# A change to a kernel

A Trainium2 kernel in Tile for eight cores. Each change is traced through the code before it is run; then its result is given, and at the end why.

## The inputs

From the reference program:

~~~python
kernel_name = 'mk_sandwich_d1_jaxref_r4_856e08'
~~~

The reference program's inputs, by name, type and shape, before any split over the cores:

~~~text
L0_attn_hidden_states: bfloat16 [4, 1024, 512]
L0_attn_W_in: bfloat16 [512, 2048]
L0_attn_b_in: bfloat16 [2048]
L0_attn_conv_w: bfloat16 [4, 1024]
L0_attn_conv_b: bfloat16 [1024]
L0_attn_W_x: bfloat16 [1024, 160]
L0_attn_W_dt: bfloat16 [128, 1024]
L0_attn_b_dt: bfloat16 [1024]
L0_attn_W_out: bfloat16 [1024, 512]
L0_attn_b_out: bfloat16 [512]
L0_attn_a_log: bfloat16 [1024, 16]
L0_attn_d_param: bfloat16 [1024]
L0_ffn_SU_ug: bfloat16 [512]
L0_ffn_SU_dp: bfloat16 [2048]
L0_ffn_Wscale_ug: bfloat16 [4096]
L0_ffn_Wscale_dp: bfloat16 [512]
L0_ffn_W_up: bfloat16 [2048, 512]
L0_ffn_W_gate: bfloat16 [2048, 512]
L0_ffn_W_down: bfloat16 [512, 2048]
~~~

## The kernel

This version passes the check below.

~~~python
import numpy as np
import ml_dtypes
from concourse import mybir
import concourse.bass as bass
AF = mybir.ActivationFunctionType
ALU = mybir.AluOpType
BF = mybir.dt.bfloat16
F32 = mybir.dt.float32
G = [list(range(8))]
W8 = ("core_a", "core_b", "hbm")
EPS = 1e-5
def input_shard_spec():
    return {
        "L0_attn_conv_w": (None, W8),
        "L0_attn_conv_b": (W8,),
        "L0_attn_W_x": (W8, None),
        "L0_attn_W_dt": (None, W8),
        "L0_attn_b_dt": (W8,),
        "L0_attn_a_log": (W8, None),
        "L0_attn_d_param": (W8,),
        "L0_ffn_W_up": (W8, None),
        "L0_ffn_W_gate": (W8, None),
        "L0_ffn_W_down": (W8, None),
        "L0_ffn_Wscale_dp": (W8,),
    }
def _had(n):
    h = np.array([[1.0]], dtype=np.float32)
    while h.shape[0] < n:
        h = np.block([[h, h], [h, -h]])
    return h
def kernel(tc, ins, outs):
    nc = tc.nc
    out = outs[0]
    I = {k.split("_", 2)[2]: v for k, v in ins.items()}
    x = I["hidden_states"]
    consts = np.zeros((128, 384), dtype=np.float32)
    consts[:, 0:128] = np.eye(128)
    consts[:, 128:256] = _had(128)
    consts[np.arange(128), 256 + np.arange(128) % 64] = 1.0
    consts[:, 320:384] = -consts[:, 256:320]
    table = nc.inline_tensor(consts.astype(ml_dtypes.bfloat16), name="consts")
    H4 = _had(4)
    H16 = _had(16)
    pid = nc.sync.partition_id()
    from contextlib import ExitStack
    with ExitStack() as es:
        cp = es.enter_context(tc.sbuf_pool(name="cp", bufs=1))
        wp = es.enter_context(tc.sbuf_pool(name="wp", bufs=2))
        psm = es.enter_context(tc.psum_pool(name="psm", bufs=2))
        psd = es.enter_context(tc.psum_pool(name="psd", bufs=2))
        psy = es.enter_context(tc.psum_pool(name="psy", bufs=1))
        dp = es.enter_context(tc.tile_pool(name="dp", bufs=2, space=bass.MemoryType.DRAM))
        def misc(name, dt=F32, n=512):
            return psm.tile([128, n], dt, name=name, tag="misc")
        cst = cp.tile([128, 384], BF, name="cst")
        nc.scalar.dma_start(out=cst[:], in_=table[:])
        ident, had, mask = cst[:, 0:128], cst[:, 128:256], cst[:, 256:320]
        xo = cp.tile([128, 4, 512], BF, name="xo")
        for b0, b1 in ((0, 1), (1, 4)):
            for h in range(2):
                nc.sync.dma_start(
                    out=xo[64 * h:64 * h + 64, b0:b1, :],
                    in_=x[b0:b1, bass.ds(pid * 64 + 512 * h, 64), :].rearrange("b q f -> q b f"),
                )
            if b0 == 0:
                wi = cp.tile([128, 4, 256], BF, name="wi")
                bi = cp.tile([128, 2], BF, name="bi")
                for g in range(2):
                    nc.sync.dma_start(
                        out=wi[:, :, 128 * g:128 * g + 128],
                        in_=I["W_in"][:, bass.ds(pid * 128 + 1024 * g, 128)].rearrange("(c p) d -> p c d", p=128),
                    )
                for g in range(2):
                    nc.sync.dma_start(out=bi[:, g:g + 1], in_=I["b_in"][bass.ds(pid * 128 + 1024 * g, 128)].rearrange("(p o) -> p o", o=1))
        wuwd = wp.tile([128, 4096], BF, name="wuwd", tag="og", bufs=1)
        wu = wuwd[:, 0:2048].rearrange("p (i f) -> p i f", i=4)
        wdn = wuwd[0:64, 2048:4096]
        wsd = cp.tile([64, 1], BF, name="wsd")
        nc.scalar.dma_start(out=wdn, in_=I["W_down"][:, :])
        nc.scalar.dma_start(out=wsd[:], in_=I["Wscale_dp"][:].rearrange("(p o) -> p o", o=1))
        vec = cp.tile([128, 7], BF, name="vec")
        nc.scalar.dma_start(out=vec[:, 0:4], in_=I["conv_w"][:, :].rearrange("k d -> d k"))
        for j, k in enumerate(("conv_b", "b_dt", "d_param")):
            nc.scalar.dma_start(out=vec[:, 4 + j:5 + j], in_=I[k][:].rearrange("(p o) -> p o", o=1))
        wx = cp.tile([128, 160], BF, name="wx")
        nc.scalar.dma_start(out=wx[:], in_=I["W_x"][:, :])
        wdt = cp.tile([128, 128], BF, name="wdt")
        nc.sync.dma_start(out=wdt[:], in_=I["W_dt"][:, :])
        alog = cp.tile([128, 16], BF, name="alog")
        nc.sync.dma_start(out=alog[:], in_=I["a_log"][:, :])
        wo = cp.tile([128, 8, 512], BF, name="wo")
        bo = cp.tile([1, 512], BF, name="bo")
        fv = cp.tile([128, 38], BF, name="fv")
        wug = [cp.tile([128, 8, 2, 256], BF, name=f"wug{c}") for c in range(4)]
        def late_loads_1():
            nc.sync.dma_start(out=fv[:, 36:38], in_=I["Wscale_ug"][bass.ds(pid * 256 + 2048, 256)].rearrange("(c p) -> p c", p=128))
            nc.sync.dma_start(out=fv[:, 0:4], in_=I["SU_ug"][:].rearrange("(c p) -> p c", p=128))
            nc.sync.dma_start(out=bo[:], in_=I["b_out"][:].rearrange("(o f) -> o f", o=1))
            for j in range(4):
                nc.sync.dma_start(out=wo[:, 2 * j:2 * j + 2, :], in_=I["W_out"][256 * j:256 * j + 256, :].rearrange("(c p) f -> p c f", p=128))
        def late_loads_2():
            for g, k in enumerate(("W_up", "W_gate")):
                nc.sync.dma_start(out=wu[:, 2 * g:2 * g + 2, :], in_=I[k][:, :].rearrange("(i p) f -> p i f", p=128))
            nc.sync.dma_start(out=fv[:, 4:20], in_=I["SU_dp"][:].rearrange("(c p) -> p c", p=128))
            nc.sync.dma_start(out=fv[:, 20:36], in_=I["Wscale_ug"][0:2048].rearrange("(c p) -> p c", p=128))
        nhalf = cp.tile([128, 4], F32, name="nhalf")
        nc.vector.memset(nhalf[:], -0.5)
        ones = cp.tile([1, 128], BF, name="ones")
        nc.vector.memset(ones[:], 1.0)
        hid = [cp.tile([128, 1027], BF, name=f"hid{i}") for i in range(2)]
        for hh in hid:
            nc.vector.memset(hh[:, 0:3], 0.0)
        pay = cp.tile([128, 256], BF, name="pay")
        nc.vector.memset(pay[:, 128:256], 0.0)
        vecf = cp.tile([128, 7], F32, name="vecf")
        diag = cp.tile([128, 5, 128], BF, name="diag")
        A = cp.tile([128, 16], F32, name="A")
        mean1 = cp.tile([128, 4], F32, name="mean1")
        nmean1 = cp.tile([128, 4], F32, name="nmean1")
        rstd1 = cp.tile([128, 4], F32, name="rstd1")
        S = {}
        W = {}
        def small(name, n=1):
            return wp.tile([128, n], F32, name=name, tag=name)
        def ln1_stats(b0, b1):
            v1 = small("v1", 4)
            for b in range(b0, b1):
                st = small("st", 6)
                mv = small("mv", 2)
                nc.vector.bn_stats(st[:], xo[:, b, :])
                nc.vector.bn_aggr(mv[:], st[:])
                nc.vector.tensor_copy(mean1[:, b:b + 1], mv[:, 0:1])
                nc.vector.tensor_scalar(v1[:, b:b + 1], mv[:, 1:2], EPS, None, ALU.add)
            nc.gpsimd.tensor_tensor(rstd1[:, b0:b1], v1[:, b0:b1], nhalf[:, b0:b1], ALU.pow)
            nc.vector.tensor_scalar(nmean1[:, b0:b1], mean1[:, b0:b1], -1.0, None, ALU.mult)
        def collective(key, outs_, sems=1):
            c = tc.collective(replica_groups=G, shared_outs=[t if isinstance(t, bass.AP) else t[:] for t in outs_], sems=sems, stream=key)
            S[key] = (c, c.__enter__())
            return S[key][1]
        def close(key):
            S.pop(key)[0].__exit__(None, None, None)
        def warm(k):
            pw = misc("pwarm")
            for _ in range(k):
                nc.tensor.matmul(pw[:, 0:384], ident, cst[:], start=True, stop=True)
        def a_norm(b):
            xn = wp.tile([128, 512], BF, name="xn", tag="xn", bufs=1)
            nc.vector.tensor_scalar(xn[:], xo[:, b, :], mean1[:, b:b + 1], rstd1[:, b:b + 1], ALU.subtract, ALU.mult)
            pt = psm.tile([128, 4, 128], BF, name="pt", tag="misc")
            for c in range(4):
                nc.tensor.transpose(pt[:, c, :], xn[:, 128 * c:128 * c + 128], ident)
            xt = wp.tile([128, 4, 128], BF, name="xt", tag="xt", bufs=1)
            nc.scalar.copy(xt[:], pt[:])
            S["xt", b] = xt
        def c1_ready(b):
            if b == 1:
                xg = wug[3][:].rearrange("p r g i -> p (r g i)").rearrange("p (r c q) -> p r c q", r=8, c=4)
            else:
                xg = wp.tile([128, 8, 4, 128], BF, name="xg", tag="xg", bufs=1)[:]
            S["xg", b] = xg
            collective("c1", [xg])
        def c1_go(b):
            cc, xg = S["c1"][1], S["xg", b]
            inc = cc.remote_dma_broadcast_einops(
                xg.rearrange("p r c q -> p r (c q)"), S.pop(("xt", b))[:].rearrange("p c q -> p (c q)"),
                remote_sem=cc.sems[0], repeat="R p f -> S p R f")
            cc.wait_inc(cc.sems[0], inc, acquire=[xg])
            close("c1")
        def a_hid(b):
            hd, xg = hid[b % 2], S["xg", b]
            for h in range(2):
                if h:
                    yield 1
                ph = misc("ph")
                for c in range(4):
                    nc.tensor.matmul(ph[:].rearrange("p (r q) -> p r q", r=8), wi[:, c, 0:128],
                                     xg[:, :, c, 64 * h:64 * h + 64], start=c == 0, stop=c == 3)
                nc.scalar.activation(hd[:, 3 + 512 * h:515 + 512 * h], ph[:], AF.Identity, bias=bi[:, 0:1])
        def a_conv(b):
            hd = hid[b % 2]
            cv = S["cv", b] = wp.tile([128, 8, 2, 64], BF, name="cv", tag="cv")
            pcs = []
            for h in range(2):
                pc = misc("pc")
                for k in range(4):
                    nc.tensor.matmul(pc[:], diag[:, k, :], hd[:, k + 512 * h:k + 512 * h + 512], start=k == 0, stop=k == 3)
                pcs.append(pc)
            yield 1
            for h, pc in enumerate(pcs):
                nc.scalar.activation(cv[:, :, h, :], pc[:].rearrange("p (s q) -> p s q", s=8), AF.Silu, bias=vec[:, 4:5])
        def a_gate(b):
            xg = S.pop(("xg", b))
            sg = S["sg", b] = wp.tile([128, 1024], BF, name="sg", tag="sg")
            for h in range(2):
                pg = misc("pg")
                for c in range(4):
                    nc.tensor.matmul(pg[:].rearrange("p (r q) -> p r q", r=8), wi[:, c, 128:256],
                                     xg[:, :, c, 64 * h:64 * h + 64], start=c == 0, stop=c == 3)
                nc.scalar.activation(sg[:, 512 * h:512 * h + 512], pg[:], AF.Silu, bias=bi[:, 1:2])
        def a_xp(b):
            xp = S["xp", b] = wp.tile([128, 8, 160], BF, name="xp", tag="xp", bufs=1)
            cvr = S["cv", b][:].rearrange("p s h q -> p s (h q)")
            for s0, s1 in ((0, 3), (3, 6), (6, 8)):
                if s0 == 6:
                    yield 1
                pp = misc("pp")
                for s in range(s0, s1):
                    nc.tensor.matmul(pp[:, 160 * (s - s0):160 * (s - s0) + 160], cvr[:, s, :], wx[:], start=True, stop=True)
                nc.scalar.copy(xp[:, s0:s1, :].rearrange("p s f -> p (s f)"), pp[:, 0:160 * (s1 - s0)])
        def c2_ready(b):
            S["xr", b] = wp.tile([128, 8, 160], BF, name="xr", tag="xr", bufs=1)
            collective("c2", [S["xr", b]])
        def c2_go(b):
            cc, xr = S["c2"][1], S["xr", b]
            inc = cc.remote_dma_broadcast_einops(xr[:], S.pop(("xp", b))[:], remote_sem=cc.sems[0], rearrange="R p S f -> S p R f")
            cc.wait_inc(cc.sems[0], inc, acquire=[xr[:]])
            close("c2")
        def a_red(b):
            xr = S.pop(("xr", b))
            pr = misc("pr")
            for r in range(8):
                nc.tensor.matmul(pr[:, 0:128], xr[:, r, 0:128], ident, start=r == 0, stop=r == 7)
            for r in range(8):
                nc.tensor.matmul(pr[0:16, 128:256], xr[:, r, 144:160], ident, start=r == 0, stop=r == 7)
            for r in range(8):
                nc.tensor.matmul(pr[:, 256:272], ident, xr[:, r, 128:144], start=r == 0, stop=r == 7)
            yield 1
            nc.scalar.copy(pay[:, 0:128], pr[:, 0:128])
            nc.scalar.copy(pay[0:16, 128:256], pr[0:16, 128:256])
            yield 1
            bd = S["bd", b] = wp.tile([128, 16, 64], BF, name="bd", tag="xp", bufs=1)
            nc.vector.tensor_tensor(bd[:], pr[:, 256:272, None].to_broadcast([128, 16, 64]),
                                    mask[:, None, :].to_broadcast([128, 16, 64]), ALU.mult)
        def c3a_ready(b):
            S["pyg", b] = wp.tile([128, 8, 256], BF, name="pyg", tag="pyg", bufs=1)
            collective("c3a", [S["pyg", b]])
        def c3a_go(b):
            cc, pyg = S["c3a"][1], S["pyg", b]
            inc = cc.remote_dma_broadcast_einops(pyg[:], pay[:], remote_sem=cc.sems[0], repeat="R p f -> S p R f")
            cc.wait_inc(cc.sems[0], inc, acquire=[pyg[:]])
            close("c3a")
        def c3b_ready(b, j0=0, j1=2):
            S["bdg", b] = S.get(("bdg", b), []) + [wp.tile([128, 8, 8, 64], BF, name="bdg", tag="bdg", bufs=3) for _ in range(j0, j1)]
            collective("c3b", S["bdg", b][j0:j1])
        def c3b_go(b, j0=0, j1=2):
            cc, bdg, bd = S["c3b"][1], S["bdg", b], S["bd", b]
            inc = 0
            for j in range(j0, j1):
                inc += cc.remote_dma_broadcast_einops(
                    bdg[j][:].rearrange("p r n t -> p r (n t)"), bd[:, 8 * j:8 * j + 8, :].rearrange("p n t -> p (n t)"),
                    remote_sem=cc.sems[0], repeat="R p f -> S p R f")
            cc.wait_inc(cc.sems[0], inc, acquire=[t[:] for t in bdg[j0:j1]])
            close("c3b")
        def a_cd(b):
            pyg = S["pyg", b]
            cd = S["cd", b] = dp.tile([16, 1024], BF, name="cd", tag="cd")
            for h in range(2):
                nc.sync.dma_start(
                    out=cd[:, 512 * h:512 * h + 512].rearrange("n (r q) -> n r q", r=8),
                    in_=pyg[0:16, :, 128 + 64 * h:192 + 64 * h])
        def a_cb(b, j):
            t = S["cb", b, j] = wp.tile([128, 2, 1024], BF, name="cb", tag="cb", bufs=4)
            nc.sync.dma_start(
                out=t[:].rearrange("p n t -> p (n t)"),
                in_=S["cd", b][2 * j:2 * j + 2, :].rearrange("n t -> (n t)").rearrange("(o f) -> o f", o=1).to_broadcast([128, 2048]))
        def a_delta(b):
            pyg = S["pyg", b]
            dl = S["dl", b] = wp.tile([128, 1024], F32, name="dl", tag="dl")
            for h in range(2):
                pd = misc("pd")
                nc.tensor.matmul(pd[:].rearrange("p (r q) -> p r q", r=8), wdt[:], pyg[:, :, 64 * h:64 * h + 64], start=True, stop=True)
                nc.scalar.activation(dl[:, 512 * h:512 * h + 512], pd[:], AF.Softplus, bias=vec[:, 5:6])
        def a_dx(b):
            dx = S["dx", b] = wp.tile([128, 8, 2, 64], BF, name="dx", tag="yg", bufs=1)
            nc.vector.tensor_tensor(dx[:].rearrange("p r h q -> p h r q"), S["dl", b][:].rearrange("p (h r q) -> p h r q", h=2, r=8),
                                    S["cv", b][:].rearrange("p r h q -> p h r q"), ALU.mult)
        def a_dxt(b):
            px = psm.tile([128, 8, 128], BF, name="px", tag="misc")
            dxr = S.pop(("dx", b))[:].rearrange("p r h q -> p r (h q)")
            for r in range(8):
                nc.tensor.transpose(px[:, r, :], dxr[:, r, :], ident)
            dxt = S["dxt", b] = wp.tile([128, 8, 128], BF, name="dxt", tag="dxt")
            if b == 0:
                nc.vector.tensor_copy(dxt[:], px[:])
            else:
                nc.scalar.copy(dxt[:], px[:])
        def p_up_scale():
            wsg = cp.tile([128, 2], F32, name="wsg")
            nc.vector.tensor_scalar(wsg[:], fv[:, 36:38], float(512 ** -0.5), None, ALU.mult)
            for i in range(2):
                nc.vector.tensor_scalar(wu[:, 2 + i, :], wu[:, 2 + i, :], wsg[:, i:i + 1], None, ALU.mult)
        def p_up_t():
            wos = S["wos"] = wp.tile([128, 4, 2, 256], BF, name="wos", tag="act", bufs=1)
            for c in range(4):
                pw = psm.tile([128, 4, 128], BF, name="pw", tag="misc")
                for i in range(4):
                    nc.tensor.transpose(pw[:, i, :], wu[:, i, 128 * c:128 * c + 128], ident)
                nc.scalar.copy(wos[:, c].rearrange("p g i -> p (g i)"), pw[:].rearrange("p i f -> p (i f)"))
                if c == 1:
                    yield 1
        def c6_ready(j):
            collective(f"c6{j % 2}", [wug[j]])
        def c6_go(j):
            cc = S[f"c6{j % 2}"][1]
            inc = cc.remote_dma_broadcast_einops(
                wug[j][:].rearrange("p r g i -> p r (g i)"), S["wos"][:, j].rearrange("p g i -> p (g i)"),
                remote_sem=cc.sems[0], repeat="R p f -> S p R f")
            cc.wait_inc(cc.sems[0], inc, acquire=[wug[j][:]])
            close(f"c6{j % 2}")
            if j == 3:
                S.pop("wos")
        def p_dn_scale():
            wsf = cp.tile([64, 1], F32, name="wsf")
            nc.vector.tensor_copy(wsf[:], wsd[:])
            nc.vector.tensor_scalar(wdn, wdn, wsf[:, 0:1], None, ALU.mult)
        def p_dn_had(j):
            if j == 0:
                S["bb"] = wp.tile([128, 4, 4, 64], BF, name="bb", tag="fo", bufs=1)
            pw = psm.tile([128, 2, 4, 64], F32, name="pw2", tag="misc")
            for k1 in range(2):
                for c2 in range(4):
                    for c1 in range(4):
                        nc.tensor.matmul(pw[:, k1, c2, :], wdn[:, 128 * (4 * c1 + c2):128 * (4 * c1 + c2) + 128],
                                         cst[0:64, 256:320] if H4[2 * j + k1, c1] > 0 else cst[0:64, 320:384], start=c1 == 0, stop=c1 == 3)
            nc.scalar.copy(S["bb"][:, 2 * j:2 * j + 2].rearrange("p k c o -> p (k c o)"), pw[:].rearrange("p k c o -> p (k c o)"))
        def p_dn_h():
            rsc = cp.tile([128, 16], F32, name="rsc")
            nc.vector.tensor_tensor(rsc[:], fv[:, 4:20], fv[:, 20:36], ALU.mult)
            nc.vector.tensor_scalar(rsc[:], rsc[:], float(2.0 ** -10), None, ALU.mult)
            nhad = wp.tile([128, 512], BF, name="nhad", tag="jk", bufs=1)[:, 0:128]
            nc.vector.tensor_scalar(nhad, had, -1.0, None, ALU.mult)
            yield 1
            wdo = S["wdo"] = wp.tile([128, 16, 64], BF, name="wdo", tag="x1", bufs=2)
            bb = S.pop("bb")
            for h in range(2):
                ph = psm.tile([128, 2, 4, 64], F32, name="phd", tag="misc")
                for k2 in range(2):
                    for c2 in range(4):
                        nc.tensor.matmul(ph[:, k2], had if H4[2 * h + k2, c2] > 0 else nhad, bb[:, :, c2, :], start=c2 == 0, stop=c2 == 3)
                nc.vector.tensor_tensor(wdo[:].rearrange("p (a b) o -> p b a o", a=4)[:, 2 * h:2 * h + 2], ph[:],
                                        rsc[:].rearrange("p (a b) -> p b a", a=4)[:, 2 * h:2 * h + 2, :, None].to_broadcast([128, 2, 4, 64]), ALU.mult)
        def c7_ready():
            W["wdg"] = cp.tile([128, 8, 16, 64], BF, name="wdg")
            collective("c7", [W["wdg"]])
        def c7_go():
            cc, wdg = S["c7"][1], W["wdg"]
            inc = cc.remote_dma_broadcast_einops(
                wdg[:].rearrange("p r c o -> p r (c o)"), S.pop("wdo")[:].rearrange("p c o -> p (c o)"),
                remote_sem=cc.sems[0], repeat="R p f -> S p R f")
            cc.wait_inc(cc.sems[0], inc, acquire=[wdg[:]])
            close("c7")
        def p_hsu():
            suf = cp.tile([128, 8], F32, name="suf")
            nc.vector.tensor_copy(suf[:, 0:4], fv[:, 0:4])
            nc.vector.tensor_scalar(suf[:, 4:8], fv[:, 0:4], -1.0, None, ALU.mult)
            hsu = W["hsu"] = cp.tile([128, 8, 128], BF, name="hsu")
            for j in range(8):
                nc.vector.tensor_scalar(hsu[:, j, :], had, suf[:, j:j + 1], None, ALU.mult)
        ws = cp.tile([128, 8], F32, name="ws")
        def p_wo_sum():
            for j in range(4):
                nc.vector.tensor_reduce(ws[:, 2 * j:2 * j + 2], wo[:, 2 * j:2 * j + 2, :], mybir.AxisListType.X, ALU.add)
        def p_wo():
            nc.vector.tensor_scalar(ws[:], ws[:], 1.0 / 512, None, ALU.mult)
            bs = cp.tile([1, 1], F32, name="bs")
            nc.vector.tensor_reduce(bs[:], bo[:], mybir.AxisListType.X, ALU.add)
            nc.vector.tensor_scalar(bs[:], bs[:], 1.0 / 512, None, ALU.mult)
            nc.vector.tensor_scalar(bo[:], bo[:], bs[:, 0:1], None, ALU.subtract)
            for r in range(8):
                nc.vector.tensor_scalar(wo[:, r, :], wo[:, r, :], ws[:, r:r + 1], None, ALU.subtract)
                if r % 3 == 2:
                    yield 1
        def rstd_of(ss, tag, lag):
            ve = small(tag + "e")
            rs = small(tag + "r")
            if lag:
                yield 1
            nc.vector.tensor_scalar(ve[:], ss[:], 1.0 / 512, EPS, ALU.mult, ALU.add)
            yield 1
            nc.gpsimd.tensor_tensor(rs[:], ve[:], nhalf[:, 0:1], ALU.pow)
            if lag:
                yield 1
            return rs
        def c4_ready(b):
            S["yr", b] = wp.tile([128, 8, 128], BF, name="yr", tag="yr", bufs=1)
            collective("c4", [S["yr", b]])
        def c4_go(b):
            cc, yr = S["c4"][1], S["yr", b]
            inc = cc.remote_dma_broadcast_einops(yr[:], S.pop(("yg", b))[:], remote_sem=cc.sems[0], rearrange="R p S f -> S p R f")
            cc.wait_inc(cc.sems[0], inc, acquire=[yr[:]])
            close("c4")
        def f_mid(b):
            yr = S.pop(("yr", b))
            po = misc("po")
            nc.tensor.matmul(po[:], ones[:], bo[:], start=True, stop=False)
            for r in range(8):
                nc.tensor.matmul(po[:], yr[:, r, :], wo[:, r, :], start=False, stop=r == 7)
                if r == 3:
                    yield 1
            yield 1
            jk = wp.tile([128, 512], BF, name="jk", tag="jk", bufs=1)
            ss = small("ss2")
            nc.scalar.activation(jk[:], po[:], AF.Square, accum_out=ss[:])
            x1 = S["x1", b] = wp.tile([128, 512], F32, name="x1", tag="x1", bufs=2)
            nc.scalar.copy(x1[:], po[:])
            rs2 = yield from rstd_of(ss, "l2", b < 2)
            nc.vector.scalar_tensor_tensor(x1[:], x1[:], rs2[:, 0:1], xo[:, b, :], ALU.mult, ALU.add)
            yield 1
            jk = wp.tile([128, 512], BF, name="jk", tag="jk", bufs=1)
            ss = small("ss3")
            nc.scalar.activation(jk[:], x1[:], AF.Square, bias=nmean1[:, b:b + 1], accum_out=ss[:])
            rs3 = yield from rstd_of(ss, "l3", b < 2)
            xm = wp.tile([128, 512], BF, name="xm", tag="xn", bufs=1)
            nc.vector.tensor_scalar(xm[:], x1[:], mean1[:, b:b + 1], rs3[:, 0:1], ALU.subtract, ALU.mult)
            yield 1
            pt = psm.tile([128, 4, 128], BF, name="pt2", tag="misc")
            for c in range(4):
                nc.tensor.transpose(pt[:, c, :], xm[:, 128 * c:128 * c + 128], ident)
            xt = wp.tile([128, 4, 128], BF, name="xt2", tag="xt", bufs=1)
            nc.scalar.copy(xt[:], pt[:])
            yield 1
            ph = misc("phx")
            for k in range(4):
                for c in range(4):
                    nc.tensor.matmul(ph[:, 128 * k:128 * k + 128], W["hsu"][:, c + (0 if H4[k, c] > 0 else 4), :],
                                     xt[:, c, :], start=c == 0, stop=c == 3)
            hx = S["hx", b] = wp.tile([128, 4, 128], BF, name="hx", tag="hx", bufs=1)
            nc.scalar.copy(hx[:], ph[:].rearrange("p (k q) -> p k q", k=4))
            S["act", b] = wp.tile([128, 16, 128], BF, name="act", tag="act", bufs=1)
        def proj(b, g, grp, pq=None):
            pq = misc("pq") if pq is None else pq
            for j in range(4):
                ch = 4 * grp + j
                for c in range(4):
                    nc.tensor.matmul(pq[:, 128 * j:128 * j + 128],
                                     wug[c][:, ch // 2, g, 128 * (ch % 2):128 * (ch % 2) + 128],
                                     S["hx", b][:, c, :], start=c == 0, stop=c == 3)
            return pq
        def f_gate(b, grp):
            pq = proj(b, 1, grp)
            sf = S["sf", b, grp] = wp.tile([128, 512], BF, name="sf", tag="sf")[:]
            nc.scalar.activation(sf, pq[:], AF.Silu)
        def f_up(b, grp):
            pq = proj(b, 0, grp)
            yield 1
            nc.vector.tensor_tensor(S["act", b][:, 4 * grp:4 * grp + 4, :].rearrange("p c q -> p (c q)"), pq[:],
                                    S.pop(("sf", b, grp)), ALU.mult)
        def f_down(b):
            act = S.pop(("act", b))
            pf = misc("pf")
            for c in range(16):
                nc.tensor.matmul(pf[:].rearrange("p (r o) -> p r o", r=8), act[:, c, :], W["wdg"][:, :, c, :], start=c == 0, stop=c == 15)
                if c % 4 == 3:
                    yield 1
            fo = wp.tile([128, 512], F32, name="fo", tag="fo", bufs=1)
            src = pf
            if b < 3:
                nc.scalar.copy(fo[:], pf[:])
                src = fo
            yield 1
            st = small("st", 6)
            mv = small("mv", 2)
            nc.vector.bn_stats(st[:], src[:])
            nc.vector.bn_aggr(mv[:], st[:])
            ve = small("l4e")
            rs = small("l4r")
            nc.vector.tensor_scalar(ve[:], mv[:, 1:2], EPS, None, ALU.add)
            yield 1
            nc.gpsimd.tensor_tensor(rs[:], ve[:], nhalf[:, 0:1], ALU.pow)
            nc.vector.tensor_scalar(fo[:], src[:], mv[:, 0:1], rs[:, 0:1], ALU.subtract, ALU.mult)
            ob = S["ob", b] = wp.tile([128, 512], BF, name="ob", tag="ob", bufs=1)
            nc.vector.tensor_tensor(ob[:], fo[:], S.pop(("x1", b))[:], ALU.add)
        def c5_ready(b):
            S["og", b] = wp.tile([128, 8, 512], BF, name="og", tag="og", bufs=1)
            collective("c5", [S["og", b]])
        def c5_go(b):
            cc, og = S["c5"][1], S["og", b]
            inc = cc.remote_dma_broadcast_einops(og[:], S.pop(("ob", b))[:], remote_sem=cc.sems[0], repeat="R p f -> S p R f")
            cc.wait_inc(cc.sems[0], inc, acquire=[og[:]])
            close("c5")
        def f_store(b):
            og = S.pop(("og", b))
            for h in range(2):
                nc.sync.dma_start(
                    out=out[b, 512 * h:512 * h + 512, :].rearrange("(r q) f -> q r f", r=8),
                    in_=og[64 * h:64 * h + 64, :, :])
        def s_exp(g):
            b, n = divmod(g, 16)
            da = S["da", g] = wp.tile([128, 1024], F32, name="da", tag="da", bufs=4)
            nc.scalar.activation(da[:], S["dl", b][:], AF.Exp, scale=A[:, n:n + 1])
        def s_dbx(g):
            b, n = divmod(g, 16)
            pb = S["pb", g] = psd.tile([128, 1024], F32, name="pb", tag="pb")
            dxt, bdg = S["dxt", b], S["bdg", b]
            for r in range(8):
                for h in range(2):
                    nc.tensor.matmul(pb[:, 512 * h + 64 * r:512 * h + 64 * r + 64],
                                     dxt[64 * h:64 * h + 64, r, :], bdg[n // 8][64 * h:64 * h + 64, r, n % 8, :], start=True, stop=True)
        def s_scan(g):
            hs = S["hs", g] = wp.tile([128, 1024], BF, name="hs", tag="hs", bufs=3)
            nc.vector.tensor_tensor_scan(hs[:], S.pop(("da", g))[:], S.pop(("pb", g))[:], 0.0, ALU.mult, ALU.add)
        def s_hc(g, eng):
            b, n = divmod(g, 16)
            hc = S["hc", g] = wp.tile([128, 1024], BF, name="hc", tag="hc", bufs=3)
            eng.tensor_tensor(hc[:], S.pop(("hs", g))[:], S["cb", b, n // 2][:, n % 2, :], ALU.mult)
        def s_sum(g):
            b, n = divmod(g, 16)
            if n == 0:
                ya = S["ya"] = psy.tile([128, 1024], F32, name="ya", tag="ya")
                for h in range(2):
                    nc.tensor.matmul(ya[:, 512 * h:512 * h + 512].rearrange("p (s q) -> p s q", s=8), diag[:, 4, :],
                                     S["cv", b][:, :, h, :], start=True, stop=False)
            hc = S.pop(("hc", g))
            for h in range(2):
                nc.tensor.matmul(S["ya"][:, 512 * h:512 * h + 512], ident, hc[:, 512 * h:512 * h + 512], start=False, stop=n == 15)
        def s_yg(b):
            yg = S["yg", b] = wp.tile([128, 8, 128], BF, name="yg", tag="yg", bufs=1)
            nc.vector.tensor_tensor(yg[:].rearrange("p s (h q) -> p h s q", h=2),
                                    S.pop("ya")[:].rearrange("p (h s q) -> p h s q", h=2, s=8),
                                    S["sg", b][:].rearrange("p (h s q) -> p h s q", h=2, s=8), ALU.mult)
        ET = mybir.EngineType
        with tc.manual_schedule(engines={ET.PE, ET.Activation, ET.DVE, ET.Pool, ET.SP}):
            late_loads_1()
            ln1_stats(0, 1)
            a_norm(0)
            c1_ready(0)
            nc.scalar.activation(A[:], alog[:], AF.Exp)
            tiny = cp.tile([128, 1], F32, name="tiny")
            nc.scalar.activation(tiny[:], A[:, 0:1], AF.Silu)
            c1_go(0)
            p_dn_scale()
            p_dn_had(0)
            nc.vector.tensor_copy(vecf[:], vec[:])
            for j in range(5):
                nc.vector.tensor_scalar(diag[:, j, :], ident, vecf[:, (0, 1, 2, 3, 6)[j]:(1, 2, 3, 4, 7)[j]], None, ALU.mult)
            nc.vector.tensor_scalar(A[:], A[:], -1.0, None, ALU.mult)
            ln1_stats(1, 4)
            warm(10)
            list(a_hid(0))
            a_norm(1)
            c1_ready(1)
            c1_go(1)
            late_loads_2()
            c2_ready(0)
            list(a_conv(0))
            list(a_xp(0))
            c2_go(0)
            a_gate(0)
            p_wo_sum()
            hid1 = a_hid(1)
            next(hid1)
            c3a_ready(0)
            red = a_red(0)
            next(red)
            list(red)
            c3a_go(0)
            c3b_ready(0, 0, 1)
            c3b_go(0, 0, 1)
            a_cd(0)
            p_hsu()
            a_delta(0)
            s_exp(0)
            a_dx(0)
            a_dxt(0)
            s_exp(1)
            s_exp(2)
            for j in range(4):
                a_cb(0, j)
            s_dbx(0)
            list(hid1)
            c3b_ready(0, 1, 2)
            nc.gpsimd.tensor_copy(tiny[:], S["dxt", 0][:, 0, 0:1])
            c3b_go(0, 1, 2)
            p_up_scale()
            side = {}
            def at(g, f, *a):
                side.setdefault(g, []).append((f, a))
            def run(g):
                todo = sorted(side.pop(g, []), key=lambda e: 0 if e[1] is None else 1 if e[0].__name__.endswith("_go") else 2)
                while todo:
                    f, a = todo.pop(0)
                    it = f if a is None else f(*a)
                    if it is not None:
                        k = next(it, 0)
                        if k:
                            side.setdefault(g + k, []).append((it, None))
            def now(f, *a):
                it = f(*a)
                if it is not None:
                    for _ in it:
                        pass
            at(0, p_up_t)
            for j in range(4):
                at((0, 11, 24, 29)[j], c6_ready, j)
                at((1, 12, 25, 30)[j], c6_go, j)
            at(2, p_wo)
            at(2, a_conv, 1)
            at(3, a_xp, 1)
            at(3, c2_ready, 1)
            at(4, c2_go, 1)
            at(5, a_gate, 1)
            at(6, a_red, 1)
            at(6, c3a_ready, 1)
            at(7, c3a_go, 1)
            at(8, c3b_ready, 1)
            at(9, c3b_go, 1)
            at(9, a_cd, 1)
            at(9, a_delta, 1)
            at(10, a_dx, 1)
            at(11, a_dxt, 1)
            at(7, p_dn_had, 1)
            at(8, p_dn_h)
            at(26, c7_ready)
            at(27, c7_go)
            at(5, a_norm, 2)
            at(5, c1_ready, 2)
            at(6, c1_go, 2)
            at(9, a_hid, 2)
            at(12, a_conv, 2)
            at(14, a_xp, 2)
            at(15, c2_ready, 2)
            at(16, c2_go, 2)
            for b in (2, 3):
                o = 16 * (b - 1)
                at(o + 2, a_red, b)
                at(o + 2, a_gate, b)
                at(o + 3, c3a_ready, b)
                at(o + 4, c3a_go, b)
                at(o + 6, a_cd, b)
                at(o + 6, a_delta, b)
                at(o + 7, c3b_ready, b)
                at(o + 8, c3b_go, b)
                at(o + 8, a_dx, b)
                at(o + 9, a_dxt, b)
                if b == 2:
                    at(o + 4, a_norm, 3)
                    at(o + 4, c1_ready, 3)
                    at(o + 5, c1_go, 3)
                    at(o + 8, a_hid, 3)
                    at(o + 12, a_conv, 3)
                    at(o + 14, a_xp, 3)
                    at(o + 15, c2_ready, 3)
                    at(o + 16, c2_go, 3)
            for b in range(4):
                for j in range(4, 8):
                    at(16 * b + 2 * j - 7, a_cb, b, j)
                if b < 3:
                    for j in range(4):
                        at(16 * b + 12 + j, a_cb, b + 1, j)
            for b in range(3):
                f = 16 * b + 16
                at(f + 1, c4_ready, b)
                at(f + 2, s_yg, b)
                at(f + 3, c4_go, b)
                at(f + 5, f_mid, b)
                gates, ups, down, c5 = {
                    0: ((20, 20, 25, 25), (21, 22, 26, 27), 28, 35),
                    1: ((17, 17, 20, 20), (18, 19, 21, 22), 23, 29),
                    2: ((13, 13, None, None), (13, 14, None, None), None, None),
                }[b]
                for grp in range(4):
                    if gates[grp]:
                        at(f + gates[grp], f_gate, b, grp)
                    if ups[grp]:
                        at(f + ups[grp], f_up, b, grp)
                if down:
                    at(f + down, f_down, b)
                    at(f + c5, c5_ready, b)
                    at(f + c5 + 1, c5_go, b)
                    at(f + c5 + 4, f_store, b)
            for g in range(64):
                if g + 3 < 64:
                    s_exp(g + 3)
                if g + 1 < 64:
                    s_dbx(g + 1)
                s_scan(g)
                if 2 < g < 63:
                    s_sum(g - 3)
                if g == 62:
                    s_sum(60)
                if g == 63:
                    s_sum(61)
                if g == 63:
                    s_hc(g, nc.vector)
                run(g)
                if g < 63:
                    s_hc(g, nc.gpsimd)
            s_sum(62)
            s_sum(63)
            c4_ready(3)
            s_yg(3)
            c4_go(3)
            while side:
                run(min(side))
            for grp in (2, 3):
                f_gate(2, grp)
            for grp in (2, 3):
                now(f_up, 2, grp)
            mid = f_mid(3)
            next(mid)
            next(mid)
            dn = f_down(2)
            for _ in range(4):
                next(dn)
            for _ in range(4):
                next(mid)
            next(dn)
            next(mid)
            c5_ready(2)
            for _ in dn:
                pass
            c5_go(2)
            f_store(2)
            for _ in mid:
                pass
            pgs = []
            for j in range(2):
                pg2 = psd.tile([128, 2, 512], F32, name="pg2", tag="pb")
                for k in range(2):
                    proj(3, 1, 2 * j + k, pg2[:, k])
                sf2 = wp.tile([128, 2, 512], BF, name="sf2", tag="hc", bufs=3)
                nc.scalar.activation(sf2[:], pg2[:], AF.Silu)
                pgs.append(sf2)
            for grp in range(4):
                S["sf", 3, grp] = pgs[grp // 2][:, grp % 2]
                now(f_up, 3, grp)
            og = wp.tile([128, 8, 512], BF, name="og", tag="og", bufs=1)
            last = tc.collective(replica_groups=G, shared_outs=[og[:]], sems=2, stream="c5")
            cc = last.__enter__()
            now(f_down, 3)
            ob = S.pop(("ob", 3))
            incs = [cc.remote_dma_broadcast_einops(og[:, :, 256 * h:256 * h + 256], ob[:, 256 * h:256 * h + 256],
                                                   remote_sem=cc.sems[h], repeat="R p f -> S p R f") for h in range(2)]
            for h in range(2):
                cc.wait_inc(cc.sems[h], incs[h], acquire=[og[:, :, 256 * h:256 * h + 256]])
            last.__exit__(None, None, None)
            for f in range(2):
                for h in range(2):
                    nc.sync.dma_start(
                        out=out[3, 512 * h:512 * h + 512, 256 * f:256 * f + 256].rearrange("(r q) f -> q r f", r=8),
                        in_=og[64 * h:64 * h + 64, :, 256 * f:256 * f + 256])
~~~

## The check

Each version is built for the chip and then run in the instruction-level simulator with its race detector on. The run must end, and the outputs must be finite and agree with the reference within bounds. A version can fail by a data race, a semaphore race, a deadlock, NaN or inf, wrong values, a read of memory that it has not written, or a refusal by the build. The simulator fills memory that was never written with NaN and refuses most reads of bytes that still belong to an earlier tile. Tile gives a tile its slot at its first write; tiles of one tag take their slots in the order in which the code first writes them, while other ready work may be reordered; a deadlock over slots is found when the kernel is built. The race detector takes semaphore waits and drains, with what follows from them, as order. Queue order serves between TensorE's matmuls and transposes, except in the row-tile case below; on another engine it does not order a compute instruction's write after an earlier compute instruction's read, whatever the distance. It also counts as data races, when nothing orders them, two engines on one PSUM bank and 32-partition quadrant, reads included; two matmuls from different row tiles of one tiling mode into one bank and quadrant; and two Pool instructions in which different Q7 cores both read or both write the same 16 partitions, the cores being counted from each operand's start partition. A wait on an engine's compute instruction covers its earlier compute instructions. Most reads of SBUF or PSUM bytes last written under another tensor's name are refused, padding included.

## Change 1, to the kernel above

~~~diff
--- before.py
+++ after.py
@@ -376,7 +376,8 @@
             if lag:
                 yield 1
             nc.vector.tensor_scalar(ve[:], ss[:], 1.0 / 512, EPS, ALU.mult, ALU.add)
-            yield 1
+            if not lag:
+                yield 1
             nc.gpsimd.tensor_tensor(rs[:], ve[:], nhalf[:, 0:1], ALU.pow)
             if lag:
                 yield 1
@@ -623,7 +624,7 @@
             for b in (2, 3):
                 o = 16 * (b - 1)
                 at(o + 2, a_red, b)
-                at(o + 2, a_gate, b)
+                at(o + 3, a_gate, b)
                 at(o + 3, c3a_ready, b)
                 at(o + 4, c3a_go, b)
                 at(o + 6, a_cd, b)
@@ -669,8 +670,6 @@
                     at(f + c5 + 1, c5_go, b)
                     at(f + c5 + 4, f_store, b)
             for g in range(64):
-                if g + 3 < 64:
-                    s_exp(g + 3)
                 if g + 1 < 64:
                     s_dbx(g + 1)
                 s_scan(g)
@@ -683,6 +682,8 @@
                 if g == 63:
                     s_hc(g, nc.vector)
                 run(g)
+                if g + 3 < 64:
+                    s_exp(g + 3)
                 if g < 63:
                     s_hc(g, nc.gpsimd)
             s_sum(62)
~~~

### Trace

1. Hunks in order.
 - `rstd_of`: the middle `yield 1` now runs only when `lag` is false, so f_mid(0) and f_mid(1) lose one step per call. It touches ve, rs and the timing of everything later in f_mid: x1, jk, xn, xt, hx, and the PSUM tag "misc".
 - `a_gate` for b = 2, 3 moves from o+2 to o+3: tags "sg" (2), "misc" (2), and the read of xg.
 - `s_exp(g + 3)` moves from before `s_dbx` to after `run(g)`: tag "da" (4), reads of dl and A.

2. s_exp. Does each scan still get its da? s_scan(g) pops da g, written by s_exp(g) at trip g-3: s_exp(3) comes at trip 0, s_exp(32) at 29, s_exp(63) at 60. Trips 0 to 2 use the three exps issued before the loop. Slot: da(g+3) replaces da(g-1), read by s_scan(g-1) one trip earlier. dl(2) is written at 22 over dl(0), whose last reader s_exp(15) is at trip 12; dl(3) at 38 follows s_exp(31) at 28. At a batch edge, s_exp(16) at trip 13 needs dl(1), from trip 9. Nothing here runs short.

3. a_gate(2) goes to 19, a_gate(3) to 35. Is xg still held? xg(2) shares its one slot with xg(3), and `at(o + 4, c1_ready, 3)` with c1_go(3) at 21 comes after 19. sg(2) reuses sg(0)'s slot, read by s_yg(0) at 18, now earlier in the text; sg(3) at 35 follows s_yg(1) at 34. The pg tiles of 19 share "misc" with pr, which a_red(2) holds from 18 to 20; one slot stays free and each pg is released by its own Silu before the next is needed. This hunk holds.

4. rstd_of: the trip numbers for f_mid(0), which starts at f+5 = 21 with lag true.
 - 21: po, r = 0..3. 22: r = 4..7. 23: Square, x1 copy, lag yield.
 - Old: 24 ve, 25 pow, 26 scalar_tensor_tensor, 27 Square, 28 ve, 29 pow, 30 xm, 31 pt2/xt2, 32 phx/hx.
 - New: 24 ve and pow, 25 scalar_tensor_tensor, 26 Square, 27 ve and pow, 28 xm, 29 pt2/xt2, 30 phx/hx.
 The ve-to-pow dependency goes from DVE to Pool and Tile supplies that wait.

5. Do single-slot SBUF tags clash at the new trips? xn: a_norm(3) at 20, xm at 28. xt: popped by c1_go(3) at 21, xt2 at 29. act shares its slot with wos, last read by c6_go(3) at 30, and act's first write is f_up(0,0) at 37. x1 has two slots, with wdo read at 27. No clash.

6. Who holds "misc" at trip 29? `at(o + 12, a_conv, 3)` with o = 16 is trip 28. It makes two tiles, `pc = misc("pc")` for h = 0 and 1, then `yield 1`. The pool is `psm`, bufs=2, and pt2 also carries `tag="misc"`. So after run(28) both slots belong to the pcs; they are released by the two Silu activations after the yield, in run(29).

7. Which comes first in run(29)? In run(28) the sort puts resumed generators (a is None) first, so f_mid(0) is resumed, emits xm, and is appended to side[29] before a_conv(3) starts and is appended. In run(29) both have key 0 and the sort is stable, so f_mid(0) precedes a_conv(3).

8. Follow the queues under `tc.manual_schedule` with PE and Activation listed. PE: the transposes into pt2 need a "misc" slot, so they wait for a pc to be released. ACT: `nc.scalar.copy(xt[:], pt[:])` stands before the pcs' Silu activations and waits for those transposes. The Trainium skill's PSUM page says ScalarE's queue is strict FIFO, so the Silu cannot pass the copy. Copy waits on transposes, transposes on a slot, the slot on a Silu behind the copy: a cycle. Does anything else free a slot? Only the pcs occupy the tag, and their sole readers are those Silus.

9. Was this absent before? At old trip 29, f_mid(0) issued only the pow on Pool; pt2 came at 31, after the pcs were freed at 29. The shortened lag alone brings the two together.

10. Weighing: the s_exp and a_gate moves hold. The lag hunk closes a cycle at trip 29 on every schedule that keeps the listed order, and a slot cycle is found when the kernel is built, before any value or race matters. The forecast is a deadlock over the "misc" PSUM slots.

Verdict before the run: it deadlocks (chance of passing: 4 in 100).

### Result

The version deadlocked.

~~~text
concourse.bass_interp.DeadlockException: Deadlock detected!
Tile pt2_1697 (needed by I-1698, InstMatmult from kernel.py::419) is waiting for a slot of tag 'misc' of pool 'psm' (bufs=2); all of that tag's slots are held by pc_1660, pc_1665.
Tile cb_1802 (needed by I-1803, InstDMACopy from kernel.py::263) is waiting for a slot of tag 'cb' (without tag= or offset=, a tile's tag is its name) of pool 'wp' (bufs=4); all of that tag's slots are held by cb_1482, cb_1670, cb_1708, cb_1768.
Tile hc_1772 (needed by I-1773, InstTensorTensor from kernel.py::506) is waiting for a slot of tag 'hc' (without tag= or offset=, a tile's tag is its name) of pool 'wp' (bufs=3); all of that tag's slots are held by hc_1634, hc_1674, hc_1712.
If the tiles on a line above must be live at the same time, raise bufs= for their tag or give some of them another tag.
Core 0, ins I-1699, InstMatmult from kernel.py::419 deadlocked waiting for instruction I-1698, InstMatmult from kernel.py::419 to start in instruction I-1699
Core 0, ins I-1700, InstMatmult from kernel.py::419 deadlocked waiting for instruction I-1699, InstMatmult from kernel.py::419 to start in instruction I-1700
Core 0, ins I-1703, InstTensorCopy from kernel.py::421 deadlocked waiting for instruction I-1700, InstMatmult from kernel.py::419 to complete in instruction I-1703
Core 0, ins I-1703, InstTensorCopy from kernel.py::421 deadlocked waiting for instruction I-1699, InstMatmult from kernel.py::419 to complete in instruction I-1703
Core 0, ins I-1703, InstTensorCopy from kernel.py::421 deadlocked waiting for instruction I-1698, InstMatmult 
~~~

## Trying a fix

Steps 6 to 8 found this fault. In the message, pt2_1697 is the f_mid(0) tile, pc_1660 and pc_1665 are the two a_conv(3) tiles filling 'misc' (bufs=2), and I-1703 is the copy on ScalarE. The pcs must be released before trip 29, or taken after phx.

~~~diff
--- before.py
+++ after.py
@@ -639,5 +639,5 @@
                     at(o + 5, c1_go, 3)
                     at(o + 8, a_hid, 3)
-                    at(o + 12, a_conv, 3)
+                    at(o + 11, a_conv, 3)
                     at(o + 14, a_xp, 3)
                     at(o + 15, c2_ready, 3)
~~~

The pcs are now taken at 27 and their Silus issued at 28, where f_mid(0) emits only xm; pt2 at 29 and phx at 30 find free slots. hid[1] is complete at 25, and cv(1) was last read at 19. For f_mid(1), pt2 at 45 and phx at 46 share 'misc' only with pf of f_down(0). The cb and hc lines look like followers of the cycle. A hidden slot or race fault elsewhere is the remaining risk. Chance of passing: 88 in 100.

The patched version passed the check.

The run confirms that the forecast schedule has no slot cycle left and that all three hunks pass together; it was not run on a chip, and no hunk was tested alone. The patch cures the fault for the check. It gives up no part of the change, only one trip between `a_hid` and `a_conv` for b = 3. "must be released before trip 29" is too narrow: Silus written in trip 29 ahead of the copy would also free the slots.

## Why change 1 failed

The rule comes from the code's order. Under `tc.manual_schedule` the listed engines keep the written order, so when a tag's slots are all held, the reads that release one must not stand behind an instruction that waits, directly or through another engine, for a tile that needs one of them. In the passing kernel the longer lag protected these lines: the pcs were freed in trip 29 and pt2 came at 31.

On a chip. The build stops while the instructions are being ordered, so no program exists and nothing reaches a chip.

The trace in hindsight. The forecast was right, and for the real cause. Steps 6 to 8 decided it.

Step 5 is false in "act's first write is f_up(0,0) at 37". f_up projects at 37, then meets `yield 1`, so its `tensor_tensor` into act falls in trip 38; the conclusion stands, since c6_go(3) is at 30. The patched version passes with both moves still in place, which agrees with the finding that the `s_exp` and `a_gate` moves hold in this check.

To carry over. When a `yield` is removed from a generator in a hand-ordered schedule, recount the trip of every later tile it writes under a shared tag. For each such trip, check which other generators hold that tag across a yield and whether their releasing reads stand behind an instruction that waits, directly or through another engine, for the new tile.
